# Mixture-of-experts phase: work split between GpSimd and VectorE for the low half of the normalised input and for the weighted expert sum

A Trainium2 kernel in raw Bass, reviewed for correctness before it was run.

## The reference

~~~python
import numpy as np
import jax
import jax.numpy as jnp
def _softmax(x, axis=-1):
    return jax.nn.softmax(x, axis=axis)
def _gelu(x):
    return jax.nn.gelu(x, approximate=True)
def _silu(x):
    return jax.nn.silu(x)
def _sigmoid(x):
    return jax.nn.sigmoid(x)
def _layernorm(x, axis=-1, eps=1e-05):
    m = jnp.mean(x, axis=axis, keepdims=True)
    v = jnp.var(x, axis=axis, keepdims=True)
    return (x - m) / jnp.sqrt(v + eps)
def _scatter_add(tgt, idx, src, axis=0):
    return tgt.at[idx].add(src)
def _segment_sum(src, seg, n):
    return jax.ops.segment_sum(src, seg, n)
kernel_name = 'mk_recurrent_d1_jaxref_r8_89405d'
def setup_inputs(seed: int=0):
    np.random.seed(seed)
    _w = jnp.asarray
    def _L0_attn_setup():
        import jax, jax.numpy as jnp
        import numpy as np
        D = 128
        H = 16
        DH = D // H
        key = jax.random.key(seed)
        ks = jax.random.split(key, 7)
        s = 0.02
        return {'z': jax.random.normal(ks[0], (8, 128, D), dtype=jnp.float32), 'ln_w': jnp.ones((D,), dtype=jnp.float32), 'ln_b': jnp.zeros((D,), dtype=jnp.float32), 'W_qkv': jax.random.normal(ks[1], (D, 3 * D), dtype=jnp.float32) * s, 'b_qkv': jnp.zeros((3 * D,), dtype=jnp.float32), 'W_proj': jax.random.normal(ks[2], (D, D), dtype=jnp.float32) * s, 'b_proj': jnp.zeros((D,), dtype=jnp.float32)}
    _L0_attn_in = _L0_attn_setup()
    def _L0_ffn_setup():
        import jax, jax.numpy as jnp
        import numpy as np
        from jax import lax
        D = 128
        H = 512
        E = 8
        TOPK = 2
        key = jax.random.key(seed)
        ks = jax.random.split(key, 7)
        s = 0.02
        return {'x': jax.random.normal(ks[0], (2, 256, D), dtype=jnp.float32), 'W1': jax.random.normal(ks[1], (E, D, H), dtype=jnp.float32) * s, 'b1': jnp.zeros((E, H), dtype=jnp.float32), 'W2': jax.random.normal(ks[2], (E, H, D), dtype=jnp.float32) * s, 'b2': jnp.zeros((E, D), dtype=jnp.float32), 'Wr': jax.random.normal(ks[3], (D, E), dtype=jnp.float32) * s, 'br': jnp.zeros((E,), dtype=jnp.float32)}
    _L0_ffn_in = _L0_ffn_setup()
    _d = {'L0_attn_z': _L0_attn_in['z'], 'L0_attn_ln_w': _L0_attn_in['ln_w'], 'L0_attn_ln_b': _L0_attn_in['ln_b'], 'L0_attn_W_qkv': _L0_attn_in['W_qkv'], 'L0_attn_b_qkv': _L0_attn_in['b_qkv'], 'L0_attn_W_proj': _L0_attn_in['W_proj'], 'L0_attn_b_proj': _L0_attn_in['b_proj'], 'L0_ffn_W1': _L0_ffn_in['W1'], 'L0_ffn_b1': _L0_ffn_in['b1'], 'L0_ffn_W2': _L0_ffn_in['W2'], 'L0_ffn_b2': _L0_ffn_in['b2'], 'L0_ffn_Wr': _L0_ffn_in['Wr'], 'L0_ffn_br': _L0_ffn_in['br']}
    _x0 = _d['L0_attn_z']
    _d['L0_attn_z'] = jax.random.normal(jax.random.fold_in(jax.random.key(seed), 1), (4, 1024, 128), dtype=_x0.dtype)
    del _x0
    return _d
def reference(L0_attn_z, L0_attn_ln_w, L0_attn_ln_b, L0_attn_W_qkv, L0_attn_b_qkv, L0_attn_W_proj, L0_attn_b_proj, L0_ffn_W1, L0_ffn_b1, L0_ffn_W2, L0_ffn_b2, L0_ffn_Wr, L0_ffn_br):
    def _L0_attn_ref(z, ln_w, ln_b, W_qkv, b_qkv, W_proj, b_proj):
        import jax, jax.numpy as jnp
        import numpy as np
        D = 128
        H = 16
        DH = D // H
        b, n, d = z.shape
        mu = jnp.mean(z, axis=-1, keepdims=True)
        var = jnp.var(z, axis=-1, keepdims=True)
        zn = (z - mu) / jnp.sqrt(var + 1e-05) * ln_w + ln_b
        qkv = (zn @ W_qkv + b_qkv).reshape(b, n, 3, H, DH)
        q = qkv[:, :, 0].transpose(0, 2, 1, 3)
        k = qkv[:, :, 1].transpose(0, 2, 1, 3)
        v = qkv[:, :, 2].transpose(0, 2, 1, 3)
        scale = 1.0 / jnp.sqrt(jnp.asarray(DH, dtype=z.dtype))
        scores = jnp.einsum('bhqd,bhkd->bhqk', q, k) * scale
        attn = jax.nn.softmax(scores, axis=-1)
        msa = jnp.einsum('bhqk,bhkd->bhqd', attn, v)
        msa_cat = msa.transpose(0, 2, 1, 3).reshape(b, n, d)
        out = msa_cat @ W_proj + b_proj
        return z + out
    def _L0_ffn_ref(x, W1, b1, W2, b2, Wr, br):
        import jax, jax.numpy as jnp
        import numpy as np
        from jax import lax
        D = 128
        H = 512
        E = 8
        TOPK = 2
        B, S, _ = x.shape
        xf = x.reshape(-1, D)
        logits = xf @ Wr + br
        topv, _ = lax.top_k(logits, TOPK)
        thresh = topv[:, TOPK - 1:TOPK]
        masked = jnp.where(logits >= thresh, logits, -jnp.inf)
        weights = jax.nn.softmax(masked, axis=-1)
        h = jax.nn.gelu(jnp.einsum('td,edh->eth', xf, W1) + b1[:, None, :], approximate=False)
        expert_out = jnp.einsum('eth,ehd->etd', h, W2) + b2[:, None, :]
        out = jnp.einsum('etd,te->td', expert_out, weights)
        return out.reshape(B, S, D)
    x = L0_attn_z
    xn = _layernorm(x, axis=-1)
    s = _L0_attn_ref(xn, L0_attn_ln_w, L0_attn_ln_b, L0_attn_W_qkv, L0_attn_b_qkv, L0_attn_W_proj, L0_attn_b_proj)
    g = _silu(_L0_ffn_ref(xn, L0_ffn_W1, L0_ffn_b1, L0_ffn_W2, L0_ffn_b2, L0_ffn_Wr, L0_ffn_br))
    x = x + s * g
    return x
_drawn_inputs = setup_inputs
def setup_inputs(seed=0):
    import zlib
    import numpy as np
    out = dict(_drawn_inputs(seed))
    spreads = {'L0_attn_ln_w': (1.0, 0.6),
     'L0_attn_ln_b': (0.0, 0.8),
     'L0_attn_b_qkv': (0.0, 0.8),
     'L0_attn_b_proj': (0.0, 0.8),
     'L0_ffn_b1': (0.0, 0.8),
     'L0_ffn_b2': (0.0, 0.1),
     'L0_ffn_br': (0.0, 0.1)}
    factors = {'L0_attn_W_qkv': 8.0, 'L0_attn_W_proj': 8.0, 'L0_ffn_W1': 2.961, 'L0_ffn_W2': 2.671}
    for name, (base, spread) in spreads.items():
        noise = np.random.default_rng([zlib.crc32(name.encode()), seed]).standard_normal(out[name].shape)
        drawn = base * np.exp(spread * noise) if base else spread * noise
        out[name] = jnp.asarray(drawn.astype(out[name].dtype))
    for name, factor in factors.items():
        out[name] = (out[name] * factor).astype(out[name].dtype)
    return out
~~~

## The kernel before

This version passed the check below.

Parts that the change does not touch are left out, as marked.

~~~python
from contextlib import ExitStack
import concourse.bass as bass
from concourse import mybir
ALU = mybir.AluOpType
ACT = mybir.ActivationFunctionType
AX = mybir.AxisListType
F32 = mybir.dt.float32
F32R = mybir.dt.float32r
BF16 = mybir.dt.bfloat16
I32 = mybir.dt.int32
P = 128
TG = 512
TT = TG // P
PARTS = 3
QROWS = 96
SROWS = QROWS + PARTS
VC = 32
EPS = 1e-5
RSQRT_GUESS = 0x5F3759DF
NEWTON = 3
class Chain:
    def __init__(self, eng, sem):
# ... lines 23 to 27 left out
        self.eng.wait_ge(self.sem, self.n)
    def end(self):
        self.sync()
        self.eng.sem_inc(self.sem, -self.n)
        self.n = 0
def run_slots(n, *plans):
    for s in range(n):
        for plan in plans:
            for step in plan.get(s, []):
                step()
def attention_and_experts(nc, x, ln_w, ln_b, w_qkv, b_qkv, w_proj, b_proj, w1, b1, w2, b2, w_r, b_r, out):
    B, N, D = x.shape
    E, _, HID = w1.shape
    H = 16
    DH = D // H
    SCALE = float(DH) ** -0.5
    NG = B * N // TG
    HC = HID // P
    HT = E * HC
    KT = N // P
    NT = N // P
    NHEAD = B * H
    HB = 4
    NIT = NHEAD // HB
    NSLOT = HT + 4
    assert D == P and N % TG == 0 and N // TG == 2 and HID % P == 0
    x_g = x.rearrange("b (g t p) d -> (b g) p t d", p=P, t=TT)
    out_g = out.rearrange("b (g t p) d -> (b g) p t d", p=P, t=TT)
    q_dram = nc.dram_tensor("q_parts_dram", (B, D, PARTS, N), BF16, kind="Internal").ap()
    k_dram = nc.dram_tensor("k_parts_dram", (PARTS, B, D, PARTS, N), BF16, kind="Internal").ap()
    w_dram = nc.dram_tensor("expert_w_dram", (NG, TT, E, P), F32, kind="Internal").ap()
    m_dram = nc.dram_tensor("neg_max_dram", (HB, PARTS * NT, P), BF16, kind="Internal").ap()
    q_rows = q_dram.rearrange("b r i t -> (b r i) t")
    k_rows = k_dram.rearrange("j b r i t -> j (b r i) t")
    with ExitStack() as ctx:
        def sb(name, shape, dt=F32, c=ctx):
            return c.enter_context(nc.sbuf_tensor(name, shape, dt))
        def sem(name):
            return ctx.enter_context(nc.semaphore(name))
        xh = sb("xn_t_hi", [P, NG, TG], F32R)
        xl = sb("xn_t_lo", [P, NG, TG], F32R)
        ffn = sb("ffn_t", [P, NG, TG])
        v_sb = sb("v_sb", [P, B * KT, D])
        q_st = sb("q_stack", [P, HB, N], BF16)
        k_st = sb("k_stack", [P, HB, N], BF16)
        ident = sb("ident", [P, P])
        ident_b = sb("ident_b", [P, P], BF16)
        cols = sb("cols", [P, 64])
        wp_sb = sb("wp_sb", [P, D])
        zero8 = sb("zero8", [P, NT])
        ffn_ctx = ExitStack()
        fs = lambda name, shape, dt=F32: sb(name, shape, dt, ffn_ctx)
        w1h = fs("w1_hi", [P, E, HID], F32R)
        w1l = fs("w1_lo", [P, E, HID], F32R)
        w2h = fs("w2_hi", [P, E, HC * D], F32R)
        w2l = fs("w2_lo", [P, E, HC * D], F32R)
        wbc = fs("expert_w_bc", [P, E, TG])
        hh = fs("h_hi", [P, 4, TG], F32R)
        hl = fs("h_lo", [P, 4, TG], F32R)
        h32 = fs("h_full", [P, 2, TG])
        prod = fs("prod", [P, 2, TG])
        rows = fs("rows", [48, P])
        xz = fs("xz", [P, TT, D])
        xnT = fs("xn_t", [P, TG])
        znT = fs("zn_t", [P, TG])
        qkf = fs("qk_full", [P, 2, TG])
        qkp = fs("qk_parts", [P, 2, PARTS, TG], BF16)
        wqkv_sb = fs("wqkv_sb", [P, 3 * D])
        wr_sb = fs("wr_sb", [P, E])
        bv_bc = fs("bv_bc", [P, D])
        br_bc = fs("br_bc", [P, E])
        st1 = fs("bn_parts", [P, TT, 6])
        mv = fs("mean_var", [P, TT, 2])
        nwt = fs("newton", [P, 4, TT])
        guess = fs("guess", [P, TT], I32)
        lg = fs("logits", [P, TT, E])
        top = fs("top8", [P, TT, 8])
        rt = fs("router", [P, 6, TT, E])
        rs = fs("router_sum", [P, 2, TT])
        wT = fs("w_t", [TT * E, P])
        ffn_ctx.close()
        w_raw = ffn
        att_ctx = ExitStack()
        ats = lambda name, shape, dt=F32: sb(name, shape, dt, att_ctx)
        p_sb = ats("p_ring", [P, 4, N])
        v_st = ats("v_stack", [P, HB, KT, VC])
# ... lines 114 to 116 left out
        nmT = ats("neg_max_t", [PARTS * NT, HB, P], BF16)
        o_sb = ats("o_sb", [P, 2, TG])
        o9 = ats("o_sum", [P, 2, NT, DH + 1])
        rden = ats("rden", [P, 2, NT])
        msa = ats("msa", [P, B * NT, D])
        msaT = ats("msa_t", [P, 2, TG])
        y1 = ats("y1", [P, 2, TG])
        y2 = ats("y2", [P, 2, TG])
        x_out = ats("x_out", [P, 2, TT, D])
        att_ctx.close()
        psum = ctx.enter_context(nc.psum_tensor("psum", [P, 8 * TG], F32))
        bank = [psum[:, i * TG:(i + 1) * TG] for i in range(8)]
        wide_banks = [psum[:, (2 + 2 * i) * TG:(4 + 2 * i) * TG] for i in range(2)]
        b5, b6, b7 = bank[5], bank[6], bank[7]
        m_tr = b7[0:PARTS * NT, 0:P // 2].bitcast(BF16)
        C_B1, C_B2 = 0, HT
        C_LNW, C_LNB, C_BQ, C_BK, C_BP = (HT + E + i for i in range(5))
        NROW = HT + E + 5
        def col(i):
            return cols[:, i:i + 1]
        s = {}
        def S(name):
            if name not in s:
                s[name] = sem("s_" + name)
            return s[name]
        for name in ("const w_raw0 w_raw1 w_raw2 w_raw3 w_hi w_lo rows ident zeros cols_t cols x xn zn t1 t2 "
                     "xnT znT xh xl lg dlt th w wt wT w_st qp_st q k v qf kf r1 p1 qp vd "
                     "h hh h32 hl m2 stt acc gate dve pool "
                     "S P PV M R nmp mT mTc m_st m_ld0 m_ld1 m_ld2 m_ld3 st0 st1 st2 st3 vst oe ot os msa "
                     "adve apool tm tmc tp y ya yg tt ty rd tx0 tx1 out0 out1 vinit tdve").split():
            S(name)
        s_wbc = [sem(f"s_wbc{e}") for e in range(E)]
        def wait(eng, name, it, per, k):
            if isinstance(it, int):
                if it * per + k > 0:
                    eng.wait_ge(S(name), it * per + k)
            else:
                eng.wait_ge(S(name), it * per + k)
        def wait_alone(pool):
            pool.wait_ge(S("ident"), 2)
        def G(t, g):
            return t[:, g, :] if isinstance(g, int) else t[:, bass.ds(g, 1), :].rearrange("p a t -> p (a t)")
        block = ctx.enter_context(nc.Block())
        QP_ST = 6 * 16
        def sp_weight(sp, n):
            e, slot = n // 2, n % 4
            if n >= 4:
                sp.wait_ge(S("w_lo"), n - 3)
            dst = w_raw[:, 4 + slot, :]
            if n % 2 == 0:
                sp.dma_start(dst, w1[e, :, :]).then_inc(S(f"w_raw{slot}"), 16)
            else:
                sp.dma_start(dst.rearrange("p (c d) -> p c d", c=HC),
                             w2[e, :, :].rearrange("(c p) d -> p c d", p=P)).then_inc(S(f"w_raw{slot}"), 16)
        def sp_load_x(sp, g):
            def step():
                wait(sp, "t2", g, 1, 0)
                src = x_g[g] if isinstance(g, int) else x_g[bass.ds(g, 1)].rearrange("a p t d -> (a p) t d")
                sp.dma_start(xz[:, :, :], src).then_inc(S("x"), 16)
            return step
        def sp_pre(sp, g):
            b, half = (g // 2, g % 2)
            def store_w():
                wait(sp, "wT", g, 1, 1)
                dst = w_dram[g] if isinstance(g, int) else w_dram[bass.ds(g, 1)].rearrange("a t e p -> (a t) e p")
                sp.dma_start(dst.rearrange("t e p -> (t e) p"), wT[:, :]).then_inc(S("w_st"), 16)
            def cut(t, bb):
                return t[bb] if isinstance(bb, int) else t[bass.ds(bb, 1)].rearrange("a r i t -> (a r) i t")
            def store_q():
                wait(sp, "qp", g, 2, 1)
                sp.dma_start(cut(q_dram, b)[:, :, tok(half)], qkp[:, 0, :, :]).then_inc(S("qp_st"), 16)
            def store_k():
                wait(sp, "qp", g, 2, 2)
                for j in range(PARTS):
                    dst = cut(k_dram[j], b)[:, :, tok(half)]
                    sp.dma_start(dst[:, 0:PARTS - j, :], qkp[:, 1, j:PARTS, :]).then_inc(S("qp_st"), 16)
                    if j:
                        sp.dma_start(dst[:, PARTS - j:PARTS, :], qkp[:, 1, 0:j, :]).then_inc(S("qp_st"), 16)
            def tok(hf):
                return slice(hf * TG, (hf + 1) * TG) if isinstance(hf, int) else bass.ds(hf * TG, TG)
            return {25: [store_w], 28: [store_q], 30: [store_k]}
        def sp_wbc(sp, g, e):
            def step():
                if e == 0:
                    wait(sp, "w_st", g, 16, 16)
                wait(sp, "stt", g, E, e + 1 - E)
                src = w_dram[g, :, e, :] if isinstance(g, int) else \
                    w_dram[bass.ds(g, 1), :, e, :].rearrange("a t p -> (a t) p")
                sp.dma_start(wbc[:, e, :].rearrange("p (t c) -> p t c", t=TT), src.partition_broadcast(P))\
                    .then_inc(s_wbc[e], 16)
            return step
        def sp_stage(sp, n, u):
            r0 = n * (DH * PARTS)
            def rows_of(t):
                return t[r0:r0 + DH * PARTS, :] if isinstance(n, int) else t[bass.ds(r0, DH * PARTS), :]
            for j in range(PARTS):
                lo = j * DH * PARTS
# ... lines 214 to 229 left out
        def _(sp):
            sp_load_x(sp, 0)()
            for r0, r1, src in ((0, HT, b1.rearrange("e (c p) -> (e c) p", p=P)), (HT, HT + E, b2),
                                (C_LNW, C_LNW + 1, ln_w.rearrange("(a p) -> a p", a=1)),
                                (C_LNB, C_LNB + 1, ln_b.rearrange("(a p) -> a p", a=1)),
# ... lines 235 to 253 left out
            def body(g):
                plan = sp_pre(sp, g + 1)
                run_slots(NSLOT, plan)
                for e in range(E):
                    sp_wbc(sp, g + 1, e)()
# ... lines 259 to 282 left out
                    wait(sp, f"out{k}", 0, 0, 16 * (g // 2))
                sp.dma_start(x_out[:, k, :, :], x_g[g]).then_inc(S(f"tx{k}"), 16)
            for g in (NG - 2, NG - 1):
                wait(sp, "ty", 0, 0, g + 1)
                sp.dma_start(out_g[g], x_out[:, g % 2, :, :]).then_inc(S(f"out{g % 2}"), 16)
            for k in (0, 1):
                sp.wait_ge(S(f"out{k}"), 16 * (NG // 2))
            sp.wait_ge(S("qp_st"), NG * QP_ST)
            sp.wait_ge(S("w_st"), NG * 16)
            sp.wait_ge(S("m_st"), NHEAD * 16)
        @block.gpsimd
        def _(pool):
            for n, t in enumerate((ident, ident_b)):
                pool.memset(t[:, :], 0.0).then_inc(S("pool"), 1)
                pool.wait_ge(S("pool"), n + 1)
                pool.affine_select(out=t[:, :], in_=t[:, :], compare_op=ALU.not_equal, fill=1.0, base=0,
                                   pattern=[[-1, P]], channel_multiplier=1).then_inc(S("ident"), 1)
            def weights_lo(n):
                e, slot = n // 2, n % 4
                hi, lo = ((w1h, w1l), (w2h, w2l))[n % 2]
                pool.wait_ge(S("w_hi"), n + 1)
                pool.tensor_tensor(lo[:, e, :], w_raw[:, 4 + slot, :], hi[:, e, :].bitcast(F32), ALU.subtract)\
                    .then_inc(S("w_lo"), 1)
            def pre(g):
                def low_x():
                    wait(pool, "xh", g, 1, 1)
                    wait_alone(pool)
                    pool.tensor_tensor(G(xl, g), xnT[:, :], G(xh, g).bitcast(F32), ALU.subtract)\
                        .then_inc(S("xl"), 1)
                def rest(w):
                    def step():
                        wait(pool, ("qf", "kf")[w], g, 1, 1)
                        pool.tensor_tensor(qkf[:, w, :], qkf[:, w, :], qkp[:, w, 0, :], ALU.subtract)\
                            .then_inc(S("r1"), 1)
                    return step
                def third(w):
                    def step():
                        wait(pool, "p1", g, 2, w + 1)
                        pool.tensor_tensor(qkp[:, w, 2, :], qkf[:, w, :], qkp[:, w, 1, :], ALU.subtract)\
                            .then_inc(S("qp"), 1)
                    return step
                return {14: [low_x], 22: [rest(0)], 23: [rest(1)], 26: [third(0)], 27: [third(1)]}
            def experts(g):
                def add(e):
                    def step():
                        wait(pool, "stt", g, E, e + 1)
                        if e > 1:
                            wait(pool, "acc", g, E - 1, e - 1)
                        wait_alone(pool)
                        pool.tensor_tensor(G(ffn, g), G(ffn, g), prod[:, e % 2, :], ALU.add).then_inc(S("acc"), 1)
                    return step
                return {4 * e + 7: [add(e)] for e in range(1, E)}
            for n in range(4):
                weights_lo(n)
            run_slots(NSLOT, pre(0))
            for n in range(4, 2 * E):
                weights_lo(n)
            run_slots(NSLOT, experts(0), pre(1))
            with pool.Fori(1, NG - 1) as g:
                run_slots(NSLOT, experts(g), pre(g + 1))
            run_slots(NSLOT, experts(NG - 1))
            pool.wait_ge(S("m2"), NG * HT)
            pool.memset(v_st[:, :, :, DH + 1:VC], 0.0).then_inc(S("vinit"), 1)
            pool.memset(v_st[:, :, :, DH:DH + 1], 1.0).then_inc(S("vinit"), 1)
            ch = Chain(pool, S("apool"))
            def stage_v(it, u):
                b, h = it // (H // HB), (it % (H // HB)) * HB + u
                wait(pool, "PV", it, HB * KT // 2, (u + 1 - HB) * KT // 2)
                if isinstance(b, int):
                    src = v_sb[:, b * KT:(b + 1) * KT, h * DH:(h + 1) * DH]
                else:
                    src = v_sb[:, bass.ds(b * KT, KT), bass.ds(h * DH, DH)]
                pool.tensor_copy(v_st[:, u, :, 0:DH], src).then_inc(S("vst"), 1)
            def neg_parts(it, u):
                wait(pool, "R", it, HB * NT, (u + 1) * NT)
                a, r = mx[:, u, :], nm[:, u, :]
                p = [nmp[:, u, i, :] for i in range(PARTS)]
                ch.mark(pool.tensor_tensor(p[0], a, zero8[:, :], ALU.add))
                ch.sync()
                ch.mark(pool.tensor_tensor(r, a, p[0], ALU.subtract))
                ch.sync()
                ch.mark(pool.tensor_copy(p[1], r))
                ch.end()
                pool.tensor_tensor(p[2], r, p[1], ALU.subtract).then_inc(S("nmp"), 1)
            def att(it, first, last):
                for u in range(HB):
# ... lines 369 to 384 left out
        def _(act):
# ... lines 386 to 392 left out
            def pre(g):
                def x_t():
                    wait(act, "t1", g, 1, 1)
                    wait(act, "xl", g, 1, 0)
                    wait(act, "lg", g, 1, 0)
                    act.activation(xnT[:, :], b5[:, :], ACT.Copy).then_inc(S("xnT"), 1)
                def z_t():
                    if isinstance(g, int) and g == 0:
# ... lines 401 to 422 left out
            def experts(g):
                def gelu(i):
                    def step():
                        wait(act, "h", g, HT, i + 1)
                        wait(act, "m2", g, HT, max(i - 3, 0) if i >= 4 else 0)
                        e, c = i // HC, i % HC
                        act.activation(hh[:, i % 4, :], bank[i % 2][:, :], ACT.Gelu, bias=col(C_B1 + i))\
                            .then_inc(S("hh"), 1)
                        wait(act, "hl", g, HT, max(i - 1, 0))
                        act.activation(h32[:, i % 2, :], bank[i % 2][:, :], ACT.Gelu, bias=col(C_B1 + i))\
                            .then_inc(S("h32"), 1)
                    return step
                return {i: [gelu(i)] for i in range(HT)}
            p0 = pre(0)
            for n in range(4):
                weights_hi(n)
            run_slots(NSLOT, p0)
            for n in range(4, 2 * E):
                weights_hi(n)
            run_slots(NSLOT, experts(0), pre(1))
            with act.Fori(1, NG - 1) as g:
                run_slots(NSLOT, experts(g), pre(g + 1))
            run_slots(NSLOT, experts(NG - 1))
            act.wait_ge(S("acc"), NG * (E - 1))
            act.activation(ffn[:, :, :], ffn[:, :, :], ACT.Silu).then_inc(S("gate"), 1)
            def neg_max_t(it, u):
                wait(act, "mT", it, HB, u + 1)
# ... lines 450 to 454 left out
            def att(it, first, last):
                for u in range(HB):
                    for kt in range(KT):
                        for a in range(2):
                            i = 2 * kt + a
                            wait(act, "S", it, HB * 2 * KT, u * 2 * KT + i + 1)
                            if a == 0 and kt % 2 == 0:
                                wait(act, "PV", it, HB * KT // 2, u * KT // 2 + kt // 2 - 1)
                            act.activation(p_sb[:, kt % 4, a * TG:(a + 1) * TG], bank[i % 2][:, :], ACT.Exp,
                                           scale=SCALE).then_inc(S("P"), 1)
                        if kt == 1:
# ... lines 466 to 487 left out
        def _(pe):
            pe.wait_ge(S("ident"), 2)
            pe.wait_ge(S("rows"), 6 * 16)
            pe.transpose(b7[:, 0:NROW], rows[0:NROW, :], ident[0:NROW, 0:NROW]).then_inc(S("cols_t"), 1)
            pe.wait_ge(S("const"), 5 * 16)
            def pre(g):
# ... lines 494 to 505 left out
                def logits():
                    wait(pe, "xnT", g, 1, 1)
                    if isinstance(g, int) and g == 0:
                        pe.wait_ge(S("cols"), 1)
# ... lines 510 to 529 left out
            def experts(g):
                def up(i):
                    def step():
                        if i == 0:
                            wait(pe, "xl", g, 1, 1)
                        if isinstance(g, int) and g == 0 and i % HC == 0:
                            pe.wait_ge(S("w_lo"), 2 * (i // HC) + 2)
                        wait(pe, "h32", g, HT, max(i - 1, 0))
                        e, c = i // HC, i % HC
                        o = bank[i % 2][:, :]
                        ws = slice(c * P, (c + 1) * P)
                        pe.matmul(o, w1h[:, e, ws], G(xh, g), start=True, stop=False)
                        pe.matmul(o, w1l[:, e, ws], G(xh, g), start=False, stop=False)
                        pe.matmul(o, w1h[:, e, ws], G(xl, g), start=False, stop=True).then_inc(S("h"), 1)
                    return step
                def down(i):
                    def step():
                        e, c = i // HC, i % HC
                        if c == 0:
                            wait(pe, "stt", g, E, max(e - 1, 0))
                        o = bank[2 + e % 2][:, :]
                        ws = slice(c * D, (c + 1) * D)
                        wait(pe, "hh", g, HT, i + 1)
                        pe.matmul(o, w2h[:, e, ws], hh[:, i % 4, :], start=(c == 0), stop=False)
                        pe.matmul(o, w2l[:, e, ws], hh[:, i % 4, :], start=False, stop=False)
                        wait(pe, "hl", g, HT, i + 1)
                        pe.matmul(o, w2h[:, e, ws], hl[:, i % 4, :], start=False, stop=(c == HC - 1))\
                            .then_inc(S("m2"), 1)
                    return step
                plan = {i: [up(i)] for i in range(HT)}
                for i in range(HT):
                    plan.setdefault(i + 2, []).append(down(i))
                return plan
            run_slots(NSLOT, pre(0))
            run_slots(NSLOT, pre(1), experts(0))
            with pe.Fori(1, NG - 1) as g:
                run_slots(NSLOT, pre(g + 1), experts(g))
            run_slots(NSLOT, experts(NG - 1))
            def max_scores(it, u, t, first=False):
                if t == 0:
                    wait(pe, f"st{u}", it, 96, 96)
                wait(pe, "R", it, HB * NT, u * NT + t - 1)
                for c in range(2):
                    m = pe.matmul(bank[2 + 2 * (t % 2) + c][:, :], q_st[0:QROWS, u, t * P:(t + 1) * P],
                                  k_st[0:QROWS, u, c * TG:(c + 1) * TG], start=True, stop=True)
                m.then_inc(S("M"), 1)
            def scores(it, u, i):
                kt, a = i // 2, i % 2
                wait(pe, "P", it, HB * 2 * KT, u * 2 * KT + i - 1)
                pe.matmul(bank[i % 2][:, :], k_st[0:SROWS, u, kt * P:(kt + 1) * P],
                          q_st[0:SROWS, u, a * TG:(a + 1) * TG], start=True, stop=True).then_inc(S("S"), 1)
            def pv(it, u, m):
                if m == 0:
# ... lines 583 to 585 left out
                for g4 in range(4):
                    kt, a = 2 * m + g4 // 2, g4 % 2
                    mm = pe.matmul(b6[VC * g4:VC * (g4 + 1), :], v_st[:, u, kt, :],
                                   p_sb[:, kt % 4, a * TG:(a + 1) * TG],
                                   start=(m == 0), stop=(m == KT // 2 - 1), skip_group_check=True)
                mm.then_inc(S("PV"), 1)
            def o_t(it, u, last_head=False):
                wait(pe, "oe", it, HB, u + 1)
                if last_head:
                    wait(pe, "os", it, HB, u)
                else:
                    wait(pe, "mTc", it, HB, u + 3)
                for j in range(TT):
                    m = pe.transpose(b7[:, j * P:(j + 1) * P], o_sb[:, u % 2, j * P:(j + 1) * P], ident[:, :])
                m.then_inc(S("ot"), 1)
            def m_t(it, u):
# ... lines 602 to 605 left out
            def att(it, first, last):
                for u in range(HB):
                    prev = (it, u - 1) if u else (it - 1, HB - 1)
                    has_prev = not (first and u == 0)
                    wait(pe, f"m_ld{u}", it, 16, 16)
                    for kt in range(KT):
# ... lines 612 to 627 left out
                        if kt >= 3 and kt % 2 == 1:
                            pv(it, u, (kt - 3) // 2)
            pe.wait_ge(S("stt"), NG * E)
            pe.wait_ge(S("h32"), NG * HT)
            pe.wait_ge(S("kf"), NG)
            pe.wait_ge(S("vd"), NG)
# ... lines 634 to 644 left out
            def msa_turn(g):
                wait(pe, "tmc", 0, 0, g - 1)
                for t in range(TT):
                    m = pe.transpose(bank[g % 2][:, t * P:(t + 1) * P], msa[:, g * TT + t, :], ident[:, :])
                m.then_inc(S("tm"), 1)
            def project(g):
# ... lines 651 to 654 left out
            def y_turn(g):
                wait(pe, "yg", 0, 0, g + 1)
                wait(pe, "ty", 0, 0, g - 1)
                for t in range(TT):
                    m = pe.transpose(bank[4 + g % 2][:, t * P:(t + 1) * P], y2[:, g % 2, t * P:(t + 1) * P],
                                     ident[:, :])
                m.then_inc(S("tt"), 1)
            pe.wait_ge(S("msa"), NHEAD)
# ... lines 663 to 670 left out
        def _(dve):
# ... lines 672 to 676 left out
            def rsqrt():
                v, y, hv, a = (nwt[:, i, :] for i in range(4))
                ch.mark(dve.tensor_scalar(v, mv[:, :, 1], EPS, None, ALU.add))
                ch.sync()
                ch.mark(dve.tensor_scalar(guess[:, :], v.bitcast(I32), 1, None, ALU.logical_shift_right))
                ch.mark(dve.tensor_scalar(hv, v, -0.5, None, ALU.mult))
                ch.sync()
                ch.mark(dve.tensor_scalar(y.bitcast(I32), guess[:, :], -1.0, float(RSQRT_GUESS), ALU.mult, ALU.add))
                for _ in range(NEWTON):
                    ch.sync()
# ... lines 687 to 689 left out
                    ch.sync()
                    ch.mark(dve.scalar_tensor_tensor(y, a, 1.5, y, ALU.add, ALU.mult))
            def stats(src):
                for t in range(TT):
# ... lines 694 to 696 left out
                for t in range(TT):
                    i = dve.bn_aggr(mv[:, t, :], st1[:, t, :])
                ch.mark(i)
                ch.sync()
            def pre(g):
                def x_stats():
                    wait(dve, "x", g, 16, 16)
                    stats(xz)
                def normalise(done):
                    def step():
                        ch.sync()
                        if done == "zn":
                            wait(dve, "t1", g, 1, 1)
                        for t in range(TT):
                            i = dve.tensor_scalar(xz[:, t, :], xz[:, t, :], mv[:, t, 0:1], nwt[:, 1, t:t + 1],
                                                  ALU.subtract, ALU.mult)
                        i.then_inc(S(done), 1)
                    return step
                def z_stats():
                    wait(dve, "xn", g, 1, 1)
                    stats(xz)
                def high_x():
                    wait(dve, "xnT", g, 1, 1)
                    dve.tensor_copy(G(xh, g), xnT[:, :]).then_inc(S("xh"), 1)
                def router_top():
                    wait(dve, "lg", g, 1, 1)
                    ch.mark(dve.tensor_tensor(lg[:, :, :], b7[:, 0:TT * E].rearrange("p (t e) -> p t e", e=E),
                                              br_bc[:, :].unsqueeze(1).broadcast_to([P, TT, E]), ALU.add))
                    ch.sync()
                    for t in range(TT):
                        i = dve.max(top[:, t, :], lg[:, t, :])
                    ch.mark(i)
                    ch.sync()
                    dve.tensor_tensor(rt[:, 0, :, :], lg[:, :, :], top[:, :, 0:1].broadcast_to([P, TT, E]),
                                      ALU.subtract).then_inc(S("dlt"), 1)
                    ch.mark(dve.tensor_tensor(rt[:, 2, :, :], lg[:, :, :], top[:, :, 1:2].broadcast_to([P, TT, E]),
                                              ALU.is_ge))
                def router_weights():
                    wait(dve, "th", g, 1, 1)
                    ch.mark(dve.tensor_scalar(rt[:, 3, :, :], rt[:, 1, :, :], 1.0, None, ALU.add))
                    ch.mark(dve.tensor_scalar(rt[:, 4, :, :], rt[:, 1, :, :], -1.0, 1.0, ALU.mult, ALU.add))
                    ch.sync()
                    ch.mark(dve.reciprocal(rt[:, 4, :, :], rt[:, 4, :, :]))
                    ch.sync()
                    ch.mark(dve.tensor_tensor(rt[:, 3, :, :], rt[:, 3, :, :], rt[:, 4, :, :], ALU.mult))
                    ch.sync()
                    ch.mark(dve.tensor_tensor(rt[:, 3, :, :], rt[:, 3, :, :], rt[:, 2, :, :], ALU.mult))
                    ch.sync()
                    ch.mark(dve.tensor_reduce(rs[:, 0, :], rt[:, 3, :, :], AX.X, ALU.add))
                    ch.sync()
                    ch.mark(dve.reciprocal(rs[:, 1, :], rs[:, 0, :]))
# ... lines 748 to 758 left out
                def values():
                    wait(dve, "v", g, 1, 1)
                    dst = v_sb[:, g * TT:(g + 1) * TT, :] if isinstance(g, int) else v_sb[:, bass.ds(g * TT, TT), :]
                    dve.tensor_tensor(dst, b7[:, :].rearrange("p (t d) -> p t d", d=D),
                                      bv_bc[:, :].unsqueeze(1).broadcast_to([P, TT, D]), ALU.add)\
                        .then_inc(S("vd"), 1)
                return {1: [x_stats], 3: [rsqrt], 5: [normalise("xn")], 7: [z_stats], 9: [rsqrt],
                        11: [normalise("zn")], 13: [high_x], 17: [router_top], 20: [router_weights],
                        24: [second(0)], 25: [second(1)], HT + 1: [values]}
            def experts(g):
                def low_h(i):
                    def step():
                        wait(dve, "h32", g, HT, i + 1)
                        wait(dve, "m2", g, HT, max(i - 3, 0))
                        dve.tensor_tensor(hl[:, i % 4, :], h32[:, i % 2, :], hh[:, i % 4, :].bitcast(F32),
                                          ALU.subtract).then_inc(S("hl"), 1)
                    return step
                def combine(e):
                    def step():
                        wait(dve, "m2", g, HT, (e + 1) * HC)
                        if isinstance(g, int):
                            dve.wait_ge(s_wbc[e], 16 * (g + 1))
                        else:
                            dve.wait_ge(s_wbc[e], 16 * g + 16)
                        if e:
                            wait(dve, "acc", g, E - 1, max(e - 2, 0))
                        dst = prod[:, e % 2, :] if e else G(ffn, g)
                        dve.scalar_tensor_tensor(dst, bank[2 + e % 2][:, :], col(C_B2 + e), wbc[:, e, :],
                                                 ALU.add, ALU.mult).then_inc(S("stt"), 1)
                    return step
                plan = {4 * e + 6: [combine(e)] for e in range(E)}
                for i in range(HT):
                    plan.setdefault(i, []).append(low_h(i))
                return plan
            run_slots(NSLOT, pre(0))
            run_slots(NSLOT, experts(0), pre(1))
            with dve.Fori(1, NG - 1) as g:
                run_slots(NSLOT, experts(g), pre(g + 1))
            run_slots(NSLOT, experts(NG - 1))
            def row_max(it, u, t):
                wait(dve, "M", it, HB * NT, u * NT + t + 1)
                pair = wide_banks[t % 2]
                dve.tensor_reduce(mx[:, u, t:t + 1], pair, AX.X, ALU.max, negate=True).then_inc(S("R"), 1)
            def head_out(it, u):
                wait(dve, "ot", it, HB, u + 1)
                turned = b7[:, :].rearrange("p (j k a r) -> p a j r k", k=2, a=2, r=VC)
                for a in range(2):
                    i = dve.tensor_reduce(o9[:, u % 2, a * TT:(a + 1) * TT, :], turned[:, a, :, 0:DH + 1, :],
                                          AX.X, ALU.add)
                i.then_inc(S("os"), 1)
                wait(dve, "os", it, HB, u + 1)
                dve.reciprocal(rden[:, u % 2, :], o9[:, u % 2, :, DH]).then_inc(S("rd"), 1)
                wait(dve, "rd", it, HB, u + 1)
                b, h = it // (H // HB), (it % (H // HB)) * HB + u
                dst = msa[:, b * NT:(b + 1) * NT, h * DH:(h + 1) * DH] if isinstance(it, int) else \
                    msa[:, bass.ds(b * NT, NT), bass.ds(h * DH, DH)]
                dve.tensor_tensor(dst, o9[:, u % 2, :, 0:DH], rden[:, u % 2, :].unsqueeze(2)
                                  .broadcast_to([P, NT, DH]), ALU.mult).then_inc(S("msa"), 1)
            def att(it, first, last):
                for u in range(HB):
                    for t in range(NT):
# ... lines 820 to 824 left out
                        if t == 4 and not (first and u == 0):
                            head_out(*((it, u - 1) if u else (it - 1, HB - 1)))
            for u in range(2):
                for t in range(NT):
# ... lines 829 to 835 left out
            def gated(g):
                k = g % 2
                wait(dve, "tp", 0, 0, g + 1)
                dve.scalar_tensor_tensor(y1[:, k, :], bank[2 + k][:, :], col(C_BP), xh[:, g, :].bitcast(F32),
                                         ALU.add, ALU.add).then_inc(S("y"), 1)
                wait(dve, "y", 0, 0, g + 1)
                wait(dve, "tt", 0, 0, g - 1)
                dve.tensor_tensor(y2[:, k, :], y1[:, k, :], xl[:, g, :].bitcast(F32), ALU.add).then_inc(S("ya"), 1)
                wait(dve, "ya", 0, 0, g + 1)
                dve.tensor_tensor(y2[:, k, :], y2[:, k, :], ffn[:, g, :], ALU.mult).then_inc(S("yg"), 1)
            def finish(g):
                k = g % 2
                wait(dve, "tt", 0, 0, g + 1)
                wait(dve, f"tx{k}", 0, 0, 16 * (g // 2 + 1))
                dst = x_out[:, k, :, :]
                dve.tensor_tensor(dst, bank[4 + k][:, :].rearrange("p (t d) -> p t d", d=D), dst, ALU.add)\
                    .then_inc(S("ty"), 1)
            for g in range(NG + 1):
# ... lines 854 to 857 left out
_INS = ["L0_attn_z", "L0_attn_ln_w", "L0_attn_ln_b", "L0_attn_W_qkv", "L0_attn_b_qkv", "L0_attn_W_proj",
        "L0_attn_b_proj", "L0_ffn_W1", "L0_ffn_b1", "L0_ffn_W2", "L0_ffn_b2", "L0_ffn_Wr", "L0_ffn_br"]
def kernel(**inputs):
# ... lines 861 to 866 left out
    for name in _INS:
        a = _np.ascontiguousarray(inputs[name])
        arrays[f"in_{name}_dram"] = a
        args.append(nc.dram_tensor(f"in_{name}_dram", a.shape, _mybir.dt.from_np(a.dtype), kind="ExternalInput").ap())
    shape = inputs["L0_attn_z"].shape
    args.append(nc.dram_tensor("out_0_dram", shape, _mybir.dt.float32, kind="ExternalOutput").ap())
# ... lines 873 to 876 left out
~~~

## The change

The change takes work off GpSimd in the expert phase. VectorE now computes the low part `xl` right after the high part `xh`. The running expert sum gets a fixed buffer `acc`, started by `combine(0)`. A last VectorE step, `total`, adds the final expert's product and writes the group's slice of `ffn`, and `NSLOT` grows by one to make room for it. The helper `wait_alone` is removed.

~~~diff
--- before.py
+++ after.py
@@ -48,9 +48,9 @@
     NT = N // P
     NHEAD = B * H
     HB = 4
     NIT = NHEAD // HB
-    NSLOT = HT + 4
+    NSLOT = HT + 5
     assert D == P and N % TG == 0 and N // TG == 2 and HID % P == 0
     x_g = x.rearrange("b (g t p) d -> (b g) p t d", p=P, t=TT)
     out_g = out.rearrange("b (g t p) d -> (b g) p t d", p=P, t=TT)
     q_dram = nc.dram_tensor("q_parts_dram", (B, D, PARTS, N), BF16, kind="Internal").ap()
@@ -85,8 +85,9 @@
         hh = fs("h_hi", [P, 4, TG], F32R)
         hl = fs("h_lo", [P, 4, TG], F32R)
         h32 = fs("h_full", [P, 2, TG])
         prod = fs("prod", [P, 2, TG])
+        acc = fs("acc", [P, TG])
         rows = fs("rows", [48, P])
         xz = fs("xz", [P, TT, D])
         xnT = fs("xn_t", [P, TG])
         znT = fs("zn_t", [P, TG])
@@ -151,10 +152,8 @@
                 if it * per + k > 0:
                     eng.wait_ge(S(name), it * per + k)
             else:
                 eng.wait_ge(S(name), it * per + k)
-        def wait_alone(pool):
-            pool.wait_ge(S("ident"), 2)
         def G(t, g):
             return t[:, g, :] if isinstance(g, int) else t[:, bass.ds(g, 1), :].rearrange("p a t -> p (a t)")
         block = ctx.enter_context(nc.Block())
         QP_ST = 6 * 16
@@ -303,13 +302,8 @@
                 pool.wait_ge(S("w_hi"), n + 1)
                 pool.tensor_tensor(lo[:, e, :], w_raw[:, 4 + slot, :], hi[:, e, :].bitcast(F32), ALU.subtract)\
                     .then_inc(S("w_lo"), 1)
             def pre(g):
-                def low_x():
-                    wait(pool, "xh", g, 1, 1)
-                    wait_alone(pool)
-                    pool.tensor_tensor(G(xl, g), xnT[:, :], G(xh, g).bitcast(F32), ALU.subtract)\
-                        .then_inc(S("xl"), 1)
                 def rest(w):
                     def step():
                         wait(pool, ("qf", "kf")[w], g, 1, 1)
                         pool.tensor_tensor(qkf[:, w, :], qkf[:, w, :], qkp[:, w, 0, :], ALU.subtract)\
@@ -320,17 +314,16 @@
                         wait(pool, "p1", g, 2, w + 1)
                         pool.tensor_tensor(qkp[:, w, 2, :], qkf[:, w, :], qkp[:, w, 1, :], ALU.subtract)\
                             .then_inc(S("qp"), 1)
                     return step
-                return {14: [low_x], 22: [rest(0)], 23: [rest(1)], 26: [third(0)], 27: [third(1)]}
+                return {22: [rest(0)], 23: [rest(1)], 26: [third(0)], 27: [third(1)]}
             def experts(g):
                 def add(e):
                     def step():
                         wait(pool, "stt", g, E, e + 1)
                         if e > 1:
                             wait(pool, "acc", g, E - 1, e - 1)
-                        wait_alone(pool)
-                        pool.tensor_tensor(G(ffn, g), G(ffn, g), prod[:, e % 2, :], ALU.add).then_inc(S("acc"), 1)
+                            pool.tensor_tensor(G(ffn, g), G(ffn, g), prod[:, e % 2, :], ALU.add).then_inc(S("acc"), 1)
                     return step
                 return {4 * e + 7: [add(e)] for e in range(1, E)}
             for n in range(4):
                 weights_lo(n)
@@ -717,8 +710,11 @@
                     stats(xz)
                 def high_x():
                     wait(dve, "xnT", g, 1, 1)
                     dve.tensor_copy(G(xh, g), xnT[:, :]).then_inc(S("xh"), 1)
+                    wait(dve, "xh", g, 1, 1)
+                    dve.tensor_tensor(G(xl, g), xnT[:, :], G(xh, g).bitcast(F32), ALU.subtract)\
+                        .then_inc(S("xl"), 1)
                 def router_top():
                     wait(dve, "lg", g, 1, 1)
                     ch.mark(dve.tensor_tensor(lg[:, :, :], b7[:, 0:TT * E].rearrange("p (t e) -> p t e", e=E),
                                               br_bc[:, :].unsqueeze(1).broadcast_to([P, TT, E]), ALU.add))
@@ -781,13 +777,18 @@
                         else:
                             dve.wait_ge(s_wbc[e], 16 * g + 16)
                         if e:
                             wait(dve, "acc", g, E - 1, max(e - 2, 0))
-                        dst = prod[:, e % 2, :] if e else G(ffn, g)
+                        dst = prod[:, e % 2, :] if e else acc[:, :]
                         dve.scalar_tensor_tensor(dst, bank[2 + e % 2][:, :], col(C_B2 + e), wbc[:, e, :],
                                                  ALU.add, ALU.mult).then_inc(S("stt"), 1)
                     return step
+                def total():
+                    wait(dve, "stt", g, E, E)
+                    wait(dve, "acc", g, E - 1, E - 2)
+                    dve.tensor_tensor(G(ffn, g), acc[:, :], prod[:, (E - 1) % 2, :], ALU.add).then_inc(S("acc"), 1)
                 plan = {4 * e + 6: [combine(e)] for e in range(E)}
+                plan[4 * E + 4] = [total]
                 for i in range(HT):
                     plan.setdefault(i, []).append(low_h(i))
                 return plan
             run_slots(NSLOT, pre(0))
~~~

## The check

The check is the build for the chip, then a run in the instruction-level simulator with its race detector on. The run must end, and the outputs must be finite and agree with the reference within bounds. The ways it can end:

A. it passes
B. a data race: two accesses to the same memory (SBUF, PSUM or DRAM) that nothing orders, a PSUM bank conflict among them
C. a semaphore race: a wait that different increments can meet, or an increment or clear that is not ordered with a wait and can change what the wait sees
D. deadlock or hang: instructions wait on each other for ever, whether the build finds the cycle, the simulator stops, or the run times out
E. NaN or inf turns up in an output or on the way
F. wrong values: finite, but they differ from the reference by more than the check allows
G. a read of memory that was never written or still holds another tile's data, or an access out of bounds
H. the build refuses the kernel: no space, an operand or instruction that the hardware rules do not allow, or a check of the builder such as low-precision accumulation
I. the chip stops the program with an error

## The review, before the run

**Semaphore `acc` (least trust).** Before the change, every GpSimd `add(e)`, e = 1..7, incremented `acc`, which made E-1 = 7 per group.

Now the `tensor_tensor(...).then_inc(S("acc"), 1)` stands inside `if e > 1:`, while the plan still runs `for e in range(1, E)`. `add(1)` therefore only waits on `stt` and increments nothing.

Group 0, in numbers:
- `add(1)`, slot 11: waits stt >= 2, which `combine(1)` at slot 10 supplies. It does nothing else, so `acc` stays 0.
- `add(2)`, slot 15: stt >= 3 is met. Then `wait(pool, "acc", g, E - 1, e - 1)` asks for acc >= 1.
- `combine(3)` on VectorE, slot 18: `max(e - 2, 0)` = 1, so it also asks for acc >= 1.
- `total`, slot 36: asks for acc >= 6 and lies behind `combine(3)` in VectorE's own stream.

The only increments of `acc` are those of `add(2..7)` and `total`. The passing version already produced exactly the NG*(E-1) that ScalarE waits for, so the omitted lines should hold no other. Nothing can raise `acc` from 0 to 1.

GpSimd stops at slot 15. VectorE stops at slot 18, before `low_h(18)`, which comes after `combine(3)` in that slot. `hl` stays at 18, so PE stops by `down(18)`, which needs hl >= 19. ScalarE stops in `gelu(20)`, whose second activation also needs hl >= 19. All of this is in the unrolled `experts(0)`, before the loop.

The count per group is still 7 (six adds plus `total`), so a check of totals alone looks right.

**Data behind the hang.** `combine(0)` now writes `acc[:, :]`, but GpSimd still reads and writes `G(ffn, g)`. For group 0 that slice was never written, since `w_raw` uses only slices 4 to 7. Expert 1's product is never added. `total` would overwrite `ffn` with `acc` plus prod of expert 7. These would be unwritten reads and wrong sums, but `add(2)` never issues.

**`xl` on VectorE.** `xh` is written, then `wait(dve, "xh", g, 1, 1)` orders the same-engine read. ScalarE overwrites `xnT` only after `wait(act, "xl", g, 1, 0)`. PE waits xl >= g+1 in `up(0)`. `xl` has one incrementer. Safe.

**`prod` before the stop.** `combine(2)` writes half 0, which `combine(0)` does not use. `combine(3)` would reuse half 1 but is blocked. No race.

**Slots.** `plan[4 * E + 4]` is slot 36, and NSLOT = 37 covers it. It collides with no `combine` (6 to 34) and no `low_h` (0 to 31). Safe.

**SBUF space.** The outer tensors take 83,488 bytes per partition and the expert-phase tensors 127,280. With the 2,048 of `acc` the sum is 212,816. The Trainium skill's SBUF page gives about 208 KiB usable, which is 212,992. By that figure it just fits, and a small hidden reservation could tip it.

**Removal of `wait_alone`.** It guarded exactly the GpSimd instructions with two register-addressed operands. `add(e)` in the loop keeps `G(ffn, g)` twice, now directly behind a register-valued wait. The new `xl` instruction on VectorE has the same form. If the helper worked around a build limit, the build would refuse first. The code shown does not say so.

**Operand rules.** `total` has two SBUF inputs that both start at partition 0. `combine` still has a single PSUM tensor input. No new PSUM bank use.

Chances: A 1%, B 2%, C 2%, D 77%, E 2%, F 2%, G 3%, H 10%, I 1%.

Forecast: D

## The result

The version deadlocked.

~~~text
DeadlockException: Deadlock detected!
simulate(): machine quiescent with 30 timeline(s) still parked — deadlock:
  core 0 I-1108: parked on SemWait { wait: SyncWait { sync_type: semaphore, id: 141, ant_name: Some("s_hl"), wait_mode: sem_ge_imm, wait_value: Some(19), wait_reg: None }, receive_overhead_ns: 8 }
  core 0 I-1110: parked on DeviceAcquire { device: Engine { engine: Activation, component: WAIT_STAGE }, role: OTHER, parts: DeviceParts { mask: 65535, mode: 0 } }
  core 0 I-114: parked on SemWait { wait: SyncWait { sync_type: semaphore, id: 126, ant_name: Some("s_wT"), wait_mode: sem_ge_imm, wait_value: Some(2), wait_reg: None }, receive_overhead_ns: 0 }
  core 0 I-2544: parked on DeviceAcquire { device: Engine { engine: PE, component: WAIT_STAGE }, role: OTHER, parts: DeviceParts { mask: 65535, mode: 0 } }
  core 0 I-2544: parked on SemWait { wait: SyncWait { sync_type: semaphore, id: 141, ant_name: Some("s_hl"), wait_mode: sem_ge_imm, wait_value: Some(19), wait_reg: None }, receive_overhead_ns: 29 }
  core 0 I-2546: parked on DeviceAcquire { device: Engine { engine: PE, component: WAIT_STAGE }, role: OTHER, parts: DeviceParts { mask: 65535, mode: 0 } }
  core 0 I-2547: parked on DeviceAcquire { device: Engine { engine: PE, component: WAIT_STAGE }, role: OTHER, parts: DeviceParts { mask: 65535, mode: 0 } }
  core 0 I-2548: parked on DeviceAcquire { device: Engine { engine: PE, component: WAIT_STAGE }, role: OTHER, parts: DeviceParts { mask: 65535, mode: 0 } }
  core 0 I-2550: parked on DeviceAcquire { device: Engine { engine: PE, component: WAIT_STAGE }, role: OTHER, parts: DeviceParts { mask: 65535, mode: 0 } }
  core 0 I-2551: parked on DeviceAcquire { device: Engine { engine: PE, component: WAIT_STAGE }, role: OTHER, parts: DeviceParts { mask: 65535, mode: 0 } }
  core 0 I-2553: parked on DeviceAcquire { device: Engine { engine: PE, component: WAIT_STAGE }, role: OTHER, parts: DeviceParts { mask: 65535, mode: 0 } }
  core 0 I-2555: parked on DeviceAcquire { device: Engine { engine: PE, component: WAIT_STAGE }, role: OTHER, parts: DeviceParts { mask: 65535, mode: 0 } }
  core 0 I-5087: parked on SemWait { wait: SyncWait { sync_type: semaphore, id: 144, ant_name: Some("s_acc"), wait_mode: sem_ge_imm, wait_value: Some(1), wait_reg: None }, receive_overhead_ns: 7 }
  core 0 I-5089: parked on DeviceAcquire { device: Engine { engi
~~~

## The repair

A later version passed the same check. Against the failing version:

~~~diff
--- before.py
+++ after.py
@@ -316,21 +316,21 @@
                             .then_inc(S("qp"), 1)
                     return step
                 return {22: [rest(0)], 23: [rest(1)], 26: [third(0)], 27: [third(1)]}
             def experts(g):
                 def add(e):
                     def step():
                         wait(pool, "stt", g, E, e + 1)
                         if e > 1:
                             wait(pool, "acc", g, E - 1, e - 1)
-                            pool.tensor_tensor(G(ffn, g), G(ffn, g), prod[:, e % 2, :], ALU.add).then_inc(S("acc"), 1)
-                    return step
-                return {4 * e + 7: [add(e)] for e in range(1, E)}
+                        pool.tensor_tensor(acc[:, :], acc[:, :], prod[:, e % 2, :], ALU.add).then_inc(S("acc"), 1)
+                    return step
+                return {4 * e + 7: [add(e)] for e in range(1, E - 1)}
             for n in range(4):
                 weights_lo(n)
             run_slots(NSLOT, pre(0))
             for n in range(4, 2 * E):
                 weights_lo(n)
             run_slots(NSLOT, experts(0), pre(1))
             with pool.Fori(1, NG - 1) as g:
                 run_slots(NSLOT, experts(g), pre(g + 1))
             run_slots(NSLOT, experts(NG - 1))
~~~

## Why

**Fault.** In the GpSimd step `add(e)`, the line `pool.tensor_tensor(G(ffn, g), G(ffn, g), prod[:, e % 2, :], ALU.add).then_inc(S("acc"), 1)` was moved inside `if e > 1:`. The plan still runs `for e in range(1, E)`. So `add(1)` waits on `stt` and then issues nothing, where it used to make the first increment of `acc`.

**Code order for group 0.**
- GpSimd: `add(1)` at slot 11, `add(2)` at slot 15, up to `add(7)` at slot 35. Each increment follows its own step's wait.
- VectorE: `combine(3)` at slot 18, then `low_h(18)` in the same slot, and `total` at slot 36.

`add(2)` asks for acc >= e - 1 = 1. `combine(3)` asks for acc >= max(e - 2, 0) = 1. The increments of `acc` shown come from `add(2)` to `add(7)` and from `total`. GpSimd's are all behind `add(2)`'s wait. VectorE's is behind `combine(3)`. So `add(2)` in effect waits for its own stream, `combine(3)` waits for GpSimd, and `acc` stays 0.

**How the message follows.** `low_h(0)` to `low_h(17)` bring `hl` to 18, and `low_h(18)` is behind `combine(3)`.
- PE's `down(18)` asks for hl >= i + 1 = 19. This is I-2544 on `s_hl`, with PE instructions queued behind it.
- ScalarE's `gelu(20)` asks for hl >= i - 1 = 19. I-1108 has that value, and I-1110 is held at the Activation wait stage.
- `s_wT` >= 2 (I-114) is the value in `store_w` for group 1. VectorE's `router_weights` for group 1 stands at slot 20, behind the block. The increment of `wT` itself is in omitted lines.
- `s_acc` >= 1 (I-5087) is the starved wait. Both `add(2)` and `combine(3)` have this value, and the text is cut off before it shows which engine.

**Repair.**
- Moving the `tensor_tensor` out of the `if` cures the hang. `add(1)` now raises `acc` to 1, which releases both waiters.
- `range(1, E - 1)` goes with it. The adds 1 to 6 give 6, `total` waits for E - 2 = 6 and gives the seventh, so each group again has E - 1 = 7. With the dedent and the new buffer but the old range there would be eight increments per group, and expert 7 would be added by both `add(7)` and `total` (not run). The range alone would leave `add(2)` starved (not run).
- `acc[:, :]` as output and input has no part in the hang. It cures a second fault behind it: `combine(0)` writes `acc`, while `add` read and wrote `G(ffn, g)`. For group 0 that slice of `ffn` would have been read before any write, and `total` would have overwritten it, losing experts 1 to 6 (not run).

These are cures: the missing addition is restored, with its increment.

**Not involved.** `NSLOT`, the move of `xl` to VectorE, `total` and the `acc` allocation are unchanged in the passing version. So is the absence of `wait_alone`.

**Not settled.** Which instruction I-5087 is, and what the cut-off lines held. Also unsettled is why `wait_alone` existed. The failing version reached `simulate()`, so the build did not refuse its absence; but the repaired `add` has no `G` operand, and the old form was never seen to complete a run without the helper.

## On a chip

The same wait would never be met on a chip: nothing in the code shown can raise `acc` from 0 to 1, so the kernel would hang. This rests on the code and on the Trainium skill's page "Debugging Trainium Hangs", which lists unsatisfiable semaphore waits as a cause of kernel hangs; no chip run is shown.

## The review in hindsight

The review was right in letter and cause. The deciding step was to list every increment of `acc` and place each behind a wait: "`add(1)` therefore only waits on `stt` and increments nothing", followed by the values asked by `add(2)` and `combine(3)`. It also noted that the count per group is still 7, so a check of totals would have passed.

The predicted stops at hl >= 19 for `down(18)` and `gelu(20)` are the values in the message.

The build refusal given 10 % did not come about: the failing version reached the simulator with the buffer `acc` in place and without `wait_alone`. The code shown could not exclude a hidden reservation, and the review said so. It also named the mismatch of `acc` and `ffn` that the repair corrects, and rightly put it behind the hang.

## What to carry to other kernels

When a step that both computes and increments a semaphore is moved under a condition, list the increments in order and check who supplies the first one, not only the total. Here the total per group was still seven, yet the increment that should raise the count from 0 to 1 was gone. When an accumulator moves to a new buffer, check that the first writer, every update and the final reader all name it, and that the loop range leaves out the item that a new last step takes over.
